# A change to a kernel

A Trainium2 kernel in raw Bass. Each change is traced through the code before it is run; then its result is given, and at the end why.

## The inputs

From the reference program:

~~~python
kernel_name = 'mk_conv_attn_hybrid_d2_conv_nchw384_r2_3d1904'
~~~

The reference program's inputs, by name, type and shape:

~~~text
x: float32 [16, 192, 32, 32]
L0_conv_ln_g: float32 [192, 32, 32]
L0_conv_ln_b: float32 [192, 32, 32]
L0_conv_wq_p: float32 [8, 24, 24]
L0_conv_bq_p: float32 [8, 24]
L0_conv_wq_d: float32 [192, 1, 3, 3]
L0_conv_bq_d: float32 [192]
L0_conv_wk_p: float32 [8, 24, 24]
L0_conv_bk_p: float32 [8, 24]
L0_conv_wk_d: float32 [192, 1, 3, 3]
L0_conv_bk_d: float32 [192]
L0_conv_wv_p: float32 [8, 24, 24]
L0_conv_bv_p: float32 [8, 24]
L0_conv_wv_d: float32 [192, 1, 3, 3]
L0_conv_bv_d: float32 [192]
L0_conv_alpha: float32 [8]
L0_conv_w_f: float32 [192, 192]
L0_conv_b_f: float32 [192]
L1_attn_W_qkv: float32 [576, 192]
L1_attn_W_proj: float32 [192, 192]
L1_attn_b_proj: float32 [192]
L1_ffn_gate_w: float32 [192, 4]
L1_ffn_gate_b: float32 [4]
L1_ffn_w1: float32 [4, 192, 768]
L1_ffn_b1: float32 [4, 768]
L1_ffn_w2: float32 [4, 768, 192]
L1_ffn_b2: float32 [4, 192]
~~~

## The kernel

This version passes the check below. Parts that the changes do not touch are left out, as marked.

~~~python
from contextlib import ExitStack
import concourse.bass as bass
from concourse import mybir
F32 = mybir.dt.float32
F32R = mybir.dt.float32r
BF16 = mybir.dt.bfloat16
I32 = mybir.dt.int32
U32 = mybir.dt.uint32
ALU = mybir.AluOpType
ACT = mybir.ActivationFunctionType
AX = mybir.AxisListType.X
NEG = -3.0e38
P = 128
BANK = 512
def hybrid_block_kernel(nc, x, ln_g, ln_b, conv_w, conv_bias_row, conv_taps, conv_bias, alpha_rows, w_f_t, b_f,
                        w_qkv_a, w_qkv_b, w_proj, w_proj_t, b_proj, gate_w_a, gate_w_b, gate_b, w1_a, w1_b, b1_t,
                        w2, b2, out):
    B, C, SH, SW = x.shape
# ... lines 19 to 34 left out
    E = gate_w_a.shape[1]
    HID = w1_a.shape[1] // E
    J = HID // P
# ... lines 38 to 42 left out
    NBLK = 2 * B * N // BANK + E - 1
    OPENED = 2 * N // BANK
    NT = NBLK * J
    W1L = HID
    WL = 4 * W1L + J * 2 * C
    BL = J + C
# ... lines 49 to 55 left out
    with ExitStack() as ctx:
        base = (nc.sbuf_base + 31) // 32 * 32
        place = [0]
        def at(name, shape, dt, offset):
            return nc.alloc_sbuf_tensor_at(name, shape, dt, offset=base + offset)
        def size(shape, dt):
            n = 1
            for s in shape[1:]:
                n *= s
            return (n * (2 if dt == BF16 else 4) + 31) // 32 * 32
        def sb(name, shape, dt=F32):
            t = at(name, shape, dt, place[0])
            place[0] += size(shape, dt)
            return t
        def sb_split(name, shape):
            hi = sb(name + "_hi", shape, F32R)
            src = at(name + "_src", shape, F32, place[0])
            lo = sb(name + "_lo", shape, F32R)
            return hi, lo, src
        w_all = sb("w_all", [P, E, WL], F32R)
        w_raw = at("w_raw", [P, E, WL], F32, 0)
# ... lines 77 to 81 left out
        assert 2 * PAIRS * RING + 2 * 4 * 2 * N <= place[0]
# ... lines 83 to 85 left out
        U = place[0]
        wconv = [sb(f"wconv{s}", [P, NH, CM]) for s in range(2)]
        wb_all = at("wb_all", [P, E, BL], F32, U)
        TAB = U + size([P, E, BL], F32)
        tab = at("tab", [1, NBLK + 1], I32, TAB)
        assert TAB + size([1, NBLK + 1], I32) <= place[0]
# ... lines 92 to 109 left out
        before = sb("before", [P, E, E])
# ... lines 111 to 132 left out
        xn = at("xn", [HALF, 2, N], F32, place[0])
        v_sb = at("v_sb", [P, NC, C], F32, place[0])
        place[0] += 4 * 2 * N
        book_at = place[0]
# ... lines 137 to 139 left out
        def book(name, shape):
            t = at(name, [P] + shape, F32, booked[0])
            booked[0] += size([P] + shape, F32)
            return t
        order_r, order_t, tab_f = book("order_r", [NBLK]), book("order_t", [NBLK]), book("tab_f", [NBLK])
        wide = book("wide", [NBLK, E])
        d_expert = book("d_expert", [E])
        assert booked[0] <= place[0]
        R_T = place[0]
        T0 = sb("T0_hi", [P, N], F32R)
        T1 = sb("T1", [P, N], F32R)
        T2 = sb("T2_lo", [P, N], F32R)
        mrow = [at(f"mrow{g}", [2 * len(GROUPS[g]), N], F32R, R_T + 4096 * g) for g in range(3)]
        R = place[0]
        K = 1024
        QS = at("QS", [P, H, N], F32R, R)
        qkt = at("qkt", [P, NC, 2, C], F32, R)
        xhat = at("xhat", [P, NC, 2 * P], F32, R)
        aTa = at("aTa", [P, N], F32, R)
        aTb = at("aTb", [CB, N], F32, R + 4 * K)
        xhat2 = at("xhat2", [P, NC, C], F32, R + 16 * K)
        routed_at = [R + 12 * K]
        def rt(name, shape):
            t = at(name, [P] + shape, F32, routed_at[0])
            routed_at[0] += size([P] + shape, F32)
            return t
        gs, gx, gate, chosen, rank = (rt(name, [NC, E]) for name in "gs gx gate chosen rank".split())
        gcmp, geq = rt("gcmp", [NC, E, E]), rt("geq", [NC, E, E])
        gsum, rowsum = rt("gsum", [NC, 4]), rt("rowsum", [E])
        cand, pick = rt("cand", [2, NC, E]), rt("pick", [2, NC])
        opened, seg = rt("opened", [E, NBLK // 2]), rt("seg", [8, E])
        assert routed_at[0] <= R + 16 * K
        attn_t = at("attn_t", [HALF, 2, HALF], F32, R + 22 * K)
        KS = at("KS", [P, H, N], F32R, R + 24 * K)
        qkve = [at(f"qkve{s}", [CM, N], F32, R + 34 * K + 4 * K * s) for s in range(2)]
        QKh = at("QKh", [P, 3, N], F32R, R + 48 * K)
        QKl = at("QKl", [P, 3, N], F32R, R + 60 * K)
        prod = [at(f"prod{n}", [P, NC, C], F32, R + (48, 62)[n] * K) for n in range(2)]
        unscaled = [at(f"unscaled{g}", [P, BANK], F32, R + (48 + 2 * g) * K) for g in range(2)]
        sums = [at(f"sums{g}", [P, BANK], F32, R + (52 + 2 * g) * K) for g in range(2)]
        vp = at("vp", [HALF, 2, N], F32, R + 54 * K)
        PT = at("PT", [P, 8, BANK], F32, R + 56 * K)
        A_END = R + 72 * K
        assert base + A_END <= nc.sbuf_usable_end, (base + A_END, nc.sbuf_usable_end)
        wp_src = [at(f"wp_src{i}", [P, C], F32, R + 65 * K + 768 * i) for i in range(4)]
        bp_src = at("bp_src", [P, 2], F32, R + 69 * K)
        bp_row = at("bp_row", [P, 2, P], F32, R + 70 * K)
        bpb = at("bpb", [P, C], F32, R + 71 * K)
        wtap = [at(f"wtap{s}", [P, NH, CM], F32, R + 54 * K + 3 * K * s) for s in range(2)]
        inside = at("inside", [1, XP], F32, R + 60 * K)
# ... lines 190 to 196 stand in the diff
        X2 = [sb(f"X2_lo{n}", [P, BANK], F32R) for n in range(2)]
        place[0] = max(place[0], R + 22 * K)
        g32 = sb("g32", [P, 2, BANK])
        g_hi = sb("g_hi", [P, 2, BANK], F32R)
        g_lo = sb("g_lo", [P, 2, BANK], F32R)
        y_sb2 = [sb(f"y_rows{n}", [P, TPC, C]) for n in range(2)]
        got = [sb(f"got{n}", [P, TPC, 2, C]) for n in range(2)]
        tt_sb = [sb(f"tokens{n}", [P, TPC, C]) for n in range(2)]
        outs_a = [sb(f"outs_a{n}", [P, BANK]) for n in range(2)]
        outs_b = [sb(f"outs_b{n}", [CB, BANK]) for n in range(2)]
        assert base + place[0] <= nc.sbuf_usable_end, (base + place[0], nc.sbuf_usable_end)
        ctx.enter_context(nc.sbuf_tensor("whole_map", [P, max(A_END, place[0]) // 4], F32))
        ps = ctx.enter_context(nc.psum_tensor("ps", [P, 8 * BANK], F32))
        def bank(b, n=1):
            return ps[:, b * BANK:(b + n) * BANK]
        def sem(name):
            return ctx.enter_context(nc.semaphore(name))
        def sems(text):
            return map(sem, text.split())
        conv_ps, qkT_ps, logit_ps, attnT_ps, mix_ps, y_ps = sems("conv_ps qkT_ps logit_ps attnT_ps mix_ps y_ps")
        lnT_ps, qk_ps, v_ps, s_ps, mT_ps, st_ps, p_used, o_ps, stat_ps, count_ps = sems(
            "lnT_ps qk_ps v_ps s_ps mT_ps st_ps p_used o_ps stat_ps count_ps")
        conv_sb, e_sb, mix_sb, T_hi, qk_hi, v_done, mrow_sb, p_sb, unscaled_sb, gexp_sb = sems(
            "conv_sb e_sb mix_sb T_hi qk_hi v_done mrow_sb p_sb unscaled_sb gexp_sb")
        chain, qkT_sb, lm_sb, attn_sb, attnT_sb, y_sb, veps, xhat_sb, T_lo, qk_lo, mx_sb, mneg_sb, at_sb, o_sb = sems(
            "chain qkT_sb lm_sb attn_sb attnT_sb y_sb veps xhat_sb T_lo qk_lo mx_sb mneg_sb at_sb o_sb")
        veps2, xhat2_sb, gsub, rowsum_sb, count_sb, slot_sb, table_sb = sems(
            "veps2 xhat2_sb gsub rowsum_sb count_sb slot_sb table_sb")
        xstat, img_veps, xg_sb, xn_sb, xn_flat, causal_sb, rstd_sb, rstd2_sb, tb_sb, img_rstd = sems(
            "xstat img_veps xg_sb xn_sb xn_flat causal_sb rstd_sb rstd2_sb tb_sb img_rstd")
        ring_ld = [sem(f"ring_ld{p}") for p in range(PAIRS)]
        v_dma = [sem(f"v_dma{p}") for p in range(2)]
        stack_ld = [sem(f"stack_ld{n}") for n in range(4)]
        m_ld = [[sem(f"m_ld{g}_{half}") for half in range(QC)] for g in range(len(GROUPS))]
        x_ld, scr_w, t_st, sent, cleared, dram_written = sems("x_ld scr_w t_st sent cleared dram_written")
        w_ld = {k: sem("w_ld_" + k) for k in "conv small proj qkv ln inside mask gate zero w1a w1b w2 bias".split()}
        setup_pool, inside_zero, setup_dve, setup_pe, w_split = sems("setup_pool inside_zero setup_dve setup_pe w_split")
# ... lines 234 to 242 stand in the diff
        tt_ld = [sem(f"tt_ld{n}") for n in range(2)]
        out_st = [sem(f"out_st{n}") for n in range(2)]
        block = ctx.enter_context(nc.Block())
        def interior(h):
            return xpad[:, h, 0:PW * (SH + 2)].rearrange("p (a b) -> p a b", b=PW)[:, 1:SH + 1, 1:SW + 1]
        def unpad_image(pool, i):
            pool.wait_ge(xn_sb, 2 * (i + 1))
            if i:
                pool.wait_ge(p_used, NS * i)
            for h in range(2):
                nc.gpsimd.tensor_copy(xn[:, h, :].rearrange("p (a b) -> p a b", b=SW), interior(h)).then_inc(xn_flat, 1)
        def last_opened(i):
            return min(OPENED * (i + 1) + E - 1, NBLK) - 1
        def load_image(sp, i):
            if i:
                sp.wait_ge(conv_ps, NH * i)
            sp.dma_start(x_sb[:, :, :], x[i].rearrange("(h p) a b -> p h (a b)", h=2)).then_inc(x_ld, 16)
        def load_windows(sp, i):
            sp.wait_ge(xn_sb, 2 * (i + 1))
            sp.dma_start(scratch.rearrange("(h p) l -> p h l", h=2), xpad[:, :, :]).then_inc(scr_w, 16)
            sp.wait_ge(scr_w, 16 * (i + 1))
            for p in range(PAIRS):
                for s, taps in enumerate(STACKS):
                    for j, tap in enumerate(taps):
                        src = scratch[2 * p * HC:2 * (p + 1) * HC, SHIFT[tap]:SHIFT[tap] + SL]
                        sp.dma_start(ring[p][s][HC * j:HC * (j + 1), :, :],
                                     src.rearrange("(h c) l -> c h l", c=HC)).then_inc(ring_ld[p], 16)
        def clear_blocks(sp, i):
            for r in range(last_opened(i - 1) + 1 if i else 0, last_opened(i) + 1):
                sp.dma_start(routed[BANK * r:BANK * (r + 1), :], zero_rows[:, :]).then_inc(cleared, 16)
        def average_mean(pe, i, at_bank):
            pe.wait_ge(xstat, 2 * i + 1)
            nc.tensor.matmul(bank(at_bank)[0:HALF, 0:1], ones_avg[:, :], pmv[:, 0:1], start=True, stop=True
                             ).then_inc(stat_ps, 1)
        def average_var(pe, i, at_bank):
            pe.wait_ge(xstat, 2 * i + 2)
            nc.tensor.matmul(bank(at_bank)[0:HALF, 1:2], ones_avg[:, :], img[:, 3:4], start=True, stop=True
                             ).then_inc(stat_ps, 1)
        def image_rstd(pool, i):
            pool.wait_ge(img_veps, i + 1)
            nc.gpsimd.tensor_tensor(img[:, 5:6], img[:, 4:5], minus_half[0:HALF, 0:1], ALU.pow).then_inc(img_rstd, 1)
        STEPS = [(g, c, kb) for g in range(len(GROUPS)) for c in range(QC) for kb in range(TPC * (c + 1))]
        NS = len(STEPS)
        DIAGONAL = [s for s, (g, c, kb) in enumerate(STEPS) if kb >= TPC * c]
        ND = len(DIAGONAL)
        def half_done(g, c):
            return max(s for s, (gg, cc, _) in enumerate(STEPS) if (gg, cc) == (g, c)) + 1
# ... lines 290 to 346 left out
        def wait_down(eng, n):
            if n % J == J - 1:
                eng.wait_ge(acc_ps, 2 * (n // J + 1))
            else:
                eng.wait_ge(down_ps, (J - 1) * (n // J) + n % J + 1)
# ... lines 352 to 360 left out
        def _(sp):
# ... lines 362 to 387 left out
            for s, taps in enumerate(STACKS):
                nt = len(taps)
                for j, tap in enumerate(taps):
                    sp.dma_start(wconv[s][HC * j:HC * (j + 1), :, :], conv_w).then_inc(w_ld["conv"], 16)
                    sp.dma_start(wtap[s][HC * j:HC * (j + 1), :, :],
                                 conv_taps[tap].partition_broadcast(HC)).then_inc(w_ld["conv"], 16)
                sp.dma_start(wconv[s][HC * nt:HC * nt + nt, :, :],
                             conv_bias_row.partition_broadcast(nt)).then_inc(w_ld["conv"], 16)
                sp.dma_start(wtap[s][HC * nt:HC * nt + nt, :, :],
                             conv_taps[taps[0]:taps[0] + nt]).then_inc(w_ld["conv"], 16)
            sp.dma_start(wqa_src[:, :], w_qkv_a).then_inc(w_ld["qkv"], 16)
            sp.dma_start(wqb_src[:, :], w_qkv_b).then_inc(w_ld["qkv"], 16)
            sp.wait_ge(dram_written, 16 * len(TAPS))
            for p in range(PAIRS):
                for s, taps in enumerate(STACKS):
                    nt = len(taps)
                    sp.dma_start(ring[p][s][HC * nt:HC * nt + nt, :, :],
                                 inside_taps[taps[0]:taps[0] + nt, :].unsqueeze(1).to_broadcast([nt, 2, SL])
                                 ).then_inc(w_ld["mask"], 16)
            load_windows(sp, 0)
            sp.wait_ge(w_ld["zero"], 16)
            clear_blocks(sp, 0)
            for i in range(B):
                if i:
                    sp.wait_ge(o_sb, NC * i)
                    sp.dma_start(tokens[i - 1], t_sb[:, :, :]).then_inc(t_st, 16)
                for h in range(NH):
                    sp.wait_ge(conv_sb, NH * i + h + 1)
                    sp.dma_start(vp[HC * (h % HPH):HC * (h % HPH + 1), h // HPH, :],
                                 qkve[h % 2][64:64 + HC, :]).then_inc(v_dma[h % 2], 16)
                def load_queries(j, first, end, signal):
                    for r, part in enumerate((QKh, QKl, QKh)):
                        sp.dma_start(QS[D * r:D * (r + 1), 2 * first + j:2 * end:2, :].bitcast(F32),
                                      part[D * j:D * (j + 1), first:end, :].bitcast(F32)).then_inc(signal, 16)
                def load_keys(j, first, end, signal):
                    for r, part in enumerate((QKh, QKh, QKl)):
                        sp.dma_start(KS[D * r:D * (r + 1), 2 * first + j:2 * end:2, :].bitcast(F32),
                                      part[64 + D * j:64 + D * (j + 1), first:end, :].bitcast(F32)).then_inc(signal, 16)
                sp.wait_ge(qk_lo, NQ * i + QK_ORDER.index((0, 1)) + 1)
                for j in range(2):
                    load_queries(j, 0, 1, stack_ld[j])
                    load_keys(j, 0, 1, stack_ld[j])
                sp.wait_ge(qk_lo, NQ * (i + 1))
                if i:
                    sp.wait_ge(sent, SENT * i)
                for j in range(2):
                    load_queries(j, 1, len(GROUPS), stack_ld[2 + j])
# ... lines 435 to 442 stand in the diff
                                     part.rearrange("p (e f) -> p e f", e=E)).then_inc(w_ld["w1" + "ab"[n]], 16)
                    for e in range(E):
                        sp.dma_start(w_raw[:, e, 4 * W1L:WL].rearrange("p (j r c) -> p j r c", r=2, c=C)[:, :, 1, :],
                                     w2[:, J * e:J * (e + 1), :]).then_inc(w_ld["w2"], 16)
                    sp.dma_start(wb_all[:, :, 0:J], b1_t.rearrange("p (e j) -> p e j", e=E)).then_inc(w_ld["bias"], 16)
                    sp.dma_start(wb_all[:, :, J:BL], b2.partition_broadcast(P)).then_inc(w_ld["bias"], 16)
            sp.wait_ge(o_sb, NC * B)
            sp.dma_start(tokens[B - 1], t_sb[:, :, :]).then_inc(t_st, 16)
            def load_block(r):
                if r >= 3:
                    sp.wait_ge(xT_ps, 2 * (r - 2))
                rows = routed[BANK * r:BANK * (r + 1), :].rearrange("(p k) c -> p k c", k=TPC)
                sp.dma_start(xgt[r % 3][:, :, 0:C], rows).then_inc(xgt_ld[r % 3], 16)
                sp.dma_start(xgt[r % 3][:, :, C:2 * P], rows[:, :, P:C]).then_inc(xgt_ld[r % 3], 16)
            def store_block(r):
                sp.wait_ge(yrow_sb, 2 * (r + 1))
                if r >= 2:
                    sp.wait_ge(yrow_st[r % 2], 16 * (r // 2))
                sp.dma_start(answers[BANK * r:BANK * (r + 1), :].rearrange("(p k) c -> p k c", k=TPC),
                             y_sb2[r % 2][:, :, :]).then_inc(yrow_st[r % 2], 16)
            def load_tokens(u):
                i, c = UNITS[u]
                if u >= 2:
                    sp.wait_ge(outT_ps, 2 * (u - 1))
                sp.dma_start(tt_sb[u % 2][:, :, :], tokens[i, :, TPC * c:TPC * (c + 1), :]).then_inc(tt_ld[u % 2], 16)
            def store_output(u):
                i, c = UNITS[u]
                o_img = out[i].rearrange("c a b -> c (a b)")[:, BANK * c:BANK * (c + 1)]
                sp.wait_ge(outs_sb, 2 * u + 1)
# ... lines 472 to 482 stand in the diff
                    store_block(r - 1)
                if r - 1 in UNIT_OF:
                    store_output(UNIT_OF[r - 1])
                if 1 <= r and r + 2 < NBLK:
                    load_block(r + 2)
            store_block(NBLK - 1)
            for u in range(len(UNITS)):
                if finish_block(u) >= NBLK:
                    load_tokens(u)
            for u in range(len(UNITS)):
                if finish_block(u) >= NBLK - 1:
                    store_output(u)
            for n in range(2):
                sp.wait_ge(out_st[n], 32 * len(UNITS) // 2)
            for n in range(2):
                sp.wait_ge(yrow_st[n], 16 * ((NBLK + 1 - n) // 2))
        @block.gpsimd
        def _(pool):
            g = nc.gpsimd
            g.memset(wconv[0][:, :, :], 0.0)
            g.memset(wconv[1][:, :, :], 0.0)
            g.memset(wtap[0][:, :, :], 0.0)
            g.memset(wtap[1][:, :, :], 0.0).then_inc(setup_pool, 1)
            g.memset(zeros[:, :], 0.0)
            g.memset(inside[:, :], 0.0).then_inc(inside_zero, 1)
            pool.wait_ge(inside_zero, 1)
            g.memset(inside[:, 0:PW * (SH + 2)].rearrange("p (a b) -> p a b", b=PW)[:, 1:SH + 1, 1:SW + 1], 1.0
                     ).then_inc(setup_pool, 1)
            g.memset(xpad[:, :, :], 0.0)
            g.memset(minus_half[:, :], -0.5)
            g.memset(ones_avg[:, :], 1.0 / HALF)
            g.memset(ones128[:, :], 1.0)
            g.memset(earlier[:, :], 1.0)
            g.memset(before[:, :, :], 0.0)
            g.memset(before_k[:, :, :], 0.0)
            g.memset(block_mask[:, :], 0.0)
            g.memset(ident[:, :], 0.0)
            g.memset(ident_bf[:, :], 0.0)
            g.memset(held[:, :], 0.0)
            g.memset(nblk[:, :, :], 0.0)
            g.memset(last_blk[:, :], 0.0)
            g.memset(total_b[:, :], 0.0)
            g.iota(opens[:, :], [[BANK, NBLK // 2]], base=0, channel_multiplier=0, allow_small_or_imprecise_dtypes=True)
            g.memset(keep_q[:, :], 0.0).then_inc(setup_pool, 1)
            pool.wait_ge(setup_pool, 3)
            for m in (ident, ident_bf):
                g.affine_select(out=m[:, :], in_=m[:, :], compare_op=ALU.not_equal, fill=1.0, base=0,
# ... lines 530 to 545 left out
            pool.wait_ge(setup_pool, 5)
            pool.wait_ge(img_rstd, 1)
            g.memset(KS[96:98, :, :].bitcast(F32), 1.0)
            g.iota(order_r[TP, :], [[1, NBLK]], base=0, channel_multiplier=0, allow_small_or_imprecise_dtypes=True)
            g.memset(d_expert[TP, 1:E], 1.0)
            g.memset(d_expert[TP, 0:1], float(1 - E))
            g.memset(tab_f[TP, :], float(E - 1)).then_inc(setup_pool, 1)
            pool.wait_ge(setup_pool, 6)
            def token_rstd(i, j):
                pool.wait_ge(veps, 2 * i + j + 1)
                ch = slice(TPC * j, TPC * (j + 1))
                g.tensor_tensor(rstd[:, 1, ch], rstd[:, 0, ch], minus_half[:, 0:TPC], ALU.pow).then_inc(rstd_sb, 1)
            def token_rstd2(i, j):
                pool.wait_ge(veps2, 2 * i + j + 1)
                ch = slice(TPC * j, TPC * (j + 1))
                g.tensor_tensor(rstd2[:, 1, ch], rstd2[:, 0, ch], minus_half[:, 0:TPC], ALU.pow).then_inc(rstd2_sb, 1)
            def no_later_keys(i, d):
                s = DIAGONAL[d]
                pool.wait_ge(p_sb, NS * i + s + 1)
                first = PT[:, 2 * (s % 4):2 * (s % 4) + 2, 0:P]
                g.affine_select(out=first, in_=first, compare_op=ALU.is_ge, fill=0.0, base=0,
                                pattern=[[0, 2], [1, P]], channel_multiplier=-1).then_inc(causal_sb, 1)
            def send(i):
                pool.wait_ge(xhat2_sb, NC * (i + 1))
                pool.wait_ge(slot_sb, i + 1)
                pool.wait_ge(cleared, 16 * (last_opened(i) + 1))
                for k in range(NC):
                    for a in range(2):
                        col = NC * i + k
                        g.indirect_dma_start(routed[:, :], bass.IndirectOffsetOnAxis(ap=slot[:, a, col:col + 1], axis=0),
                                             xhat2[:, k, :], None).then_inc(sent, 16)
            for i in range(B):
                unpad_image(pool, i)
                if i:
                    send(i - 1)
                token_rstd(i, 0)
                token_rstd(i, 1)
                pool.wait_ge(xhat_sb, NC * (i + 1))
                g.tensor_tensor(t_sb[:, :, :], t_sb[:, :, :],
                                b2p_bc[:, :].unsqueeze(1).to_broadcast([P, NC, C]), ALU.add).then_inc(tb_sb, 1)
                for d in range(ND):
                    no_later_keys(i, d)
                    if d == 11 and i + 1 < B:
                        image_rstd(pool, i + 1)
                token_rstd2(i, 0)
                token_rstd2(i, 1)
            send(B - 1)
            pool.wait_ge(w_split, 1)
# ... lines 594 to 605 stand in the diff
                              ).then_inc(bcur_sb, 1)
            def fetch(u):
                i, c = UNITS[u]
                last = last_opened(i)
                for n in range(2):
                    pool.wait_ge(yrow_st[n], 16 * ((last + 2 - n) // 2))
                if u >= 2:
                    pool.wait_ge(comb, 2 * TPC * (u - 1))
                for kk in range(TPC):
                    for a in range(2):
                        col = NC * i + TPC * c + kk
# ... lines 617 to 626 stand in the diff
                if finish_block(u) >= NBLK + 2:
                    fetch(u)
        @block.vector
        def _(dve):
            v = nc.vector
            links = [0]
            def link(ins):
                links[0] += 1
                ins.then_inc(chain, 1)
                dve.wait_ge(chain, links[0])
            def stats(i, q):
                if q == 0:
                    dve.wait_ge(x_ld, 16 * (i + 1))
                ins = v.bn_stats(pstat[:, q, :], x_sb[:, q // 2, BANK * (q % 2):BANK * (q % 2 + 1)])
                if q == 3:
                    link(ins)
            def partition_mean(i):
                v.bn_aggr(pmv[:, :], pstat[:, :, :]).then_inc(xstat, 1)
            def deviation(i, at_bank):
                dve.wait_ge(xstat, 2 * i + 1)
                dve.wait_ge(stat_ps, 2 * i + 1)
                link(v.tensor_copy(img[:, 0:1], bank(at_bank)[0:HALF, 0:1]))
                link(v.tensor_tensor(img[:, 1:2], pmv[:, 0:1], img[:, 0:1], ALU.subtract))
                link(v.tensor_tensor(img[:, 2:3], img[:, 1:2], img[:, 1:2], ALU.mult))
                v.tensor_tensor(img[:, 3:4], img[:, 2:3], pmv[:, 1:2], ALU.add).then_inc(xstat, 1)
            def variance(i, at_bank):
                dve.wait_ge(stat_ps, 2 * i + 2)
                v.tensor_scalar(img[:, 4:5], bank(at_bank)[0:HALF, 1:2], 1e-5, None, ALU.add).then_inc(img_veps, 1)
            def gain(i, h):
                if i == 0 and h == 0:
                    dve.wait_ge(w_ld["ln"], 32)
                v.scalar_tensor_tensor(out=x_sb[:, h, :], in0=x_sb[:, h, :], scalar=img[:, 0:1],
                                       in1=lng[:, h, :], op0=ALU.subtract, op1=ALU.mult).then_inc(xg_sb, 1)
            def shift(i, h):
                if h == 0:
                    dve.wait_ge(img_rstd, i + 1)
                    dve.wait_ge(xg_sb, 2 * (i + 1))
                    if i:
                        dve.wait_ge(xn_flat, 2 * i)
                        dve.wait_ge(scr_w, 16 * i)
                rows = lambda a: a.rearrange("p (a b) -> p a b", b=SW)
                v.scalar_tensor_tensor(out=interior(h), in0=rows(x_sb[:, h, :]), scalar=img[:, 5:6],
                                       in1=rows(lnb[:, h, :]), op0=ALU.mult, op1=ALU.add).then_inc(xn_sb, 1)
            for q in range(4):
                stats(0, q)
            partition_mean(0)
            dve.wait_ge(setup_pool, 5)
            v.tensor_copy(ident_r[:, :], ident[:, :]).then_inc(setup_dve, 1)
# ... lines 675 to 852 left out
            def open_blocks(i):
# ... lines 854 to 865 left out
                pairs = cand[:, 0, 0:E, :]
                link(v.tensor_tensor(pairs, before[:, :, :], opening.unsqueeze(1).to_broadcast([P, E, E]), ALU.mult))
                link(v.tensor_reduce(first, pairs, AX, ALU.add))
# ... lines 869 to 911 left out
            def finish_table():
                v.tensor_copy(tab[:, 0:NBLK], tab_f[TP, :]).then_inc(table_sb, 1)
# ... lines 914 to 936 left out
            for i in range(B):
# ... lines 938 to 966 left out
                if i + 1 == B:
                    for e in range(E):
                        for n in range(2):
                            splits.append((w_all[:, e, 2 * n * W1L:(2 * n + 1) * W1L],
                                           w_all[:, e, (2 * n + 1) * W1L:(2 * n + 2) * W1L],
                                           w_raw[:, e, (2 * n + 1) * W1L:(2 * n + 2) * W1L]))
                        both, raw = (w[:, e, 4 * W1L:WL].rearrange("p (j r c) -> p j r c", r=2, c=C)
                                     for w in (w_all, w_raw))
                        splits.append((both[:, :, 0, :], both[:, :, 1, :], raw[:, :, 1, :]))
                def split(n):
# ... lines 977 to 981 left out
                    else:
                        ins.then_inc(w_split, 1)
# ... lines 984 to 1014 left out
            def low_part(n):
                dve.wait_ge(gelu_sb, n + 1)
                v.tensor_tensor(g_lo[:, n % 2, :], g32[:, n % 2, :], g_hi[:, n % 2, :].bitcast(F32),
                                ALU.subtract).then_inc(lo_sb, 1)
            def low_x(r, half):
                dve.wait_ge(xT_hi, 2 * r + half + 1)
                if half == 0:
                    v.tensor_tensor(X2[r % 2][:, :], bank(LATE), X0[r % 2][:, :].bitcast(F32), ALU.subtract
                                    ).then_inc(xT_lo, 1)
                else:
                    v.tensor_tensor(X1[r % 2][64:P, :], bank(LATE)[64:P, :], X1[r % 2][64:P, :].bitcast(F32),
                                    ALU.subtract).then_inc(xT_lo, 1)
            def answer(r, pair):
                dve.wait_ge(acc_ps, 2 * r + pair + 1)
                if pair == 0:
                    dve.wait_ge(bcur_sb, r + 1)
                    if r >= 2:
                        dve.wait_ge(yrow_st[r % 2], 16 * (r // 2))
                for tt in (2 * pair, 2 * pair + 1):
                    v.tensor_tensor(y_sb2[r % 2][:, tt, :], bank(acc_bank(r, tt))[:, 0:C], bcur[r % 2][:, J:BL],
                                    ALU.add).then_inc(y_acc, 1)
                for tt in (2 * pair, 2 * pair + 1):
                    dve.wait_ge(y_acc, TPC * r + tt + 1)
                    ins = v.tensor_tensor(y_sb2[r % 2][:, tt, :], bank(acc_bank(r, tt))[:, C:2 * C],
                                          y_sb2[r % 2][:, tt, :], ALU.add)
                ins.then_inc(yrow_sb, 1)
# ... lines 1041 to 1054 left out
            for n in range(NT):
                r, j = n // J, n % J
# ... lines 1057 to 1063 left out
                if j == J - 1 and r + 1 in UNIT_OF:
# ... lines 1065 to 1076 left out
        def _(act):
# ... lines 1078 to 1158 left out
            def high_x(r, half):
                act.wait_ge(xT_ps, 2 * r + half + 1)
                if r >= 2:
                    act.wait_ge(up_ps, J * (r - 1))
                a.activation((X0, X1)[half][r % 2][:, :], bank(LATE), ACT.Copy).then_inc(xT_hi, 1)
# ... lines 1164 to 1171 left out
            for n in range(NT):
                r, j = n // J, n % J
                act.wait_ge(up_ps, n + 1)
                if j == 0:
                    act.wait_ge(bcur_sb, r + 1)
                if n >= 2:
                    wait_down(act, n - 2)
                    act.wait_ge(lo_sb, n - 1)
                b1 = bcur[r % 2][:, j:j + 1]
                a.activation(g32[:, n % 2, :], bank(n % 2), ACT.Gelu, bias=b1)
                a.activation(g_hi[:, n % 2, :], bank(n % 2), ACT.Gelu, bias=b1).then_inc(gelu_sb, 1)
# ... lines 1183 to 1195 left out
        def _(pe):
# ... lines 1197 to 1392 left out
                    if h == HPH + 1:
                        channel_products(i, 0)
                        if i:
                            counts(i - 1)
                    if h == HPH + 2:
                        attention_transpose(i, 0)
                    if h == HPH + 3:
                        mixing(i, 0)
                conv_transposes(i, NH - 1)
                channel_products(i, 1)
                pe.wait_ge(mix_sb, 2 * i + 1)
                pe.wait_ge(xn_flat, 2 * (i + 1))
                for p in range(2):
                    pe.wait_ge(v_dma[p], 16 * NH // 2 * (i + 1))
                for k in range(4):
                    input_and_first_heads(i, k)
                attention_transpose(i, 1)
                mixing(i, 1)
                pe.wait_ge(mix_sb, 2 * i + 2)
                for k in range(NC):
                    if k >= 4:
                        pe.wait_ge(y_sb, NC * i + k - 3)
                        input_and_first_heads(i, k)
                    last_heads(i, k)
                norm_transposes(i, 0)
                for n in range(QK_FIRST):
                    queries_keys(i, n)
                norm_transposes(i, 1)
                for n in range(QK_FIRST, NQ):
                    queries_keys(i, n)
                for k in range(NC):
                    values_of_tokens(i, k)
                pass1(i, schedule(i).before)
                pe.wait_ge(v_done, NC * (i + 1))
                if not i:
                    pe.wait_ge(setup_pool, 6)
                for s in range(NS + 1):
                    if s < NS:
                        scores(i, s)
                        pass1(i, schedule(i).at[s])
                    if s:
                        values(i, s - 1)
                    if s in (OUT_STEP, OUT_STEP + 1):
                        for k in range(2 * (s - OUT_STEP), 2 * (s - OUT_STEP) + 2):
                            output_projection(i, k)
                for k in range(TPC, NC):
                    output_projection(i, k)
# ... lines 1440 to 1445 stand in the diff
                    return
                kind, idx, part = LATE_USES[n - 1]
                if kind == "x":
                    pe.wait_ge(xT_lo, 2 * idx + part + 1)
                    pe.wait_ge(xT_hi, 2 * idx + part + 1)
                else:
                    pe.wait_ge(outs_sb, 2 * idx + part + 1)
            def x_transposes(r, half):
                late_free(("x", r, half))
                if half == 0:
                    pe.wait_ge(xgt_ld[r % 3], 32 * (r // 3 + 1))
                for tt in range(TPC):
                    last = t.transpose(bank(LATE)[:, P * tt:P * (tt + 1)], xgt[r % 3][:, tt, P * half:P * (half + 1)],
                                       ident[:, :])
                last.then_inc(xT_ps, 1)
            def out_transposes(u, part):
                late_free(("out", u, part))
                pe.wait_ge(comb, 2 * TPC * (u + 1))
                c0, rows = ((0, P), (P, CB))[part]
                for kk in range(TPC):
                    last = t.transpose(bank(LATE)[0:rows, P * kk:P * (kk + 1)], tt_sb[u % 2][:, kk, c0:c0 + rows],
                                       ident[:, :])
                last.then_inc(outT_ps, 1)
            def up(n):
                r, j = n // J, n % J
# ... lines 1471 to 1477 stand in the diff
                x0, x1, x2 = X0[r % 2], X1[r % 2], X2[r % 2]
                for m, (act_part, part) in enumerate(((x0, 0), (x0, 1), (x2, 0), (x1, 2), (x1, 3))):
# ... lines 1480 to 1488 stand in the diff
                        if j == 0:
                            pos = TPC * r + tt - 5
                            if pos >= 0:
                                pe.wait_ge(yrow_sb, 2 * (pos // TPC) + pos % TPC // 2 + 1)
                        t.matmul(bank(acc_bank(r, tt))[:, 0:2 * C], g_hi[:, n % 2, P * tt:P * (tt + 1)], w2j,
                                 start=j == 0, stop=False, skip_group_check=True)
                    if pair == 0:
                        pe.wait_ge(lo_sb, n + 1)
                    for tt in (2 * pair, 2 * pair + 1):
                        last = t.matmul(bank(acc_bank(r, tt))[:, 0:C], g_lo[:, n % 2, P * tt:P * (tt + 1)],
                                        w2j[:, 0:C], start=False, stop=j == J - 1, skip_group_check=True)
                    if j == J - 1:
                        last.then_inc(acc_ps, 1)
                    elif pair == 1:
                        last.then_inc(down_ps, 1)
            for half in range(2):
                x_transposes(0, half)
            up(0)
# ... lines 1507 to 1512 stand in the diff
                    x_transposes(r + 1, j // 3)
# ... lines 1514 to 1524 stand in the diff
                        out_transposes(u, part)
def kernel(**inputs):
    import numpy as np
    import concourse.bacc as bacc
    from concourse.bass_utils import run_bass_kernel_spmd
    a = {k: np.asarray(v) for k, v in inputs.items()}
    f = np.float32
    nh, hc = a["L0_conv_bq_p"].shape
    kinds = "qkv"
    def per_kind(parts):
        pad = np.zeros(parts[0].shape[:-1] + (32 - hc,), f)
        return np.ascontiguousarray(np.concatenate([parts[0], pad, parts[1], pad, parts[2]], axis=-1))
    conv_w = per_kind([a[f"L0_conv_w{k}_p"].transpose(2, 0, 1) for k in kinds])
    conv_bias_row = per_kind([a[f"L0_conv_b{k}_p"] for k in kinds])
    conv_taps = per_kind([a[f"L0_conv_w{k}_d"].reshape(nh, hc, 9).transpose(2, 0, 1) for k in kinds])
    conv_bias = np.ascontiguousarray(per_kind([a[f"L0_conv_b{k}_d"].reshape(nh, hc) for k in kinds]).T)
    alpha_rows = np.ascontiguousarray(np.repeat(a["L0_conv_alpha"], hc).reshape(2, -1).T)
    w = a["L1_attn_W_qkv"].reshape(6, 3, -1, a["L1_attn_W_qkv"].shape[1])
    c = w.shape[-1]
    k_, q_, v_ = (w[:, n].reshape(-1, c) for n in range(3))
    w_qkv = np.concatenate([part[64 * g:64 * (g + 1)] for g in range(3) for part in (q_, k_)] + [v_]).T
    def ab(m):
        return np.ascontiguousarray(m[:128]), np.ascontiguousarray(np.concatenate([m[128:], m[128:]]))
    w_qkv_a, w_qkv_b = ab(w_qkv)
    gate_a, gate_b2 = ab(a["L1_ffn_gate_w"])
    w1_a, w1_b = ab(a["L1_ffn_w1"].transpose(1, 0, 2).reshape(c, -1))
    e, hid, _ = a["L1_ffn_w2"].shape
    arrays = {
        "x": a["x"], "ln_g": a["L0_conv_ln_g"], "ln_b": a["L0_conv_ln_b"],
        "conv_w": conv_w, "conv_bias_row": conv_bias_row, "conv_taps": conv_taps, "conv_bias": conv_bias,
        "alpha_rows": alpha_rows, "w_f_t": a["L0_conv_w_f"].T, "b_f": a["L0_conv_b_f"],
        "w_qkv_a": w_qkv_a, "w_qkv_b": w_qkv_b,
        "w_proj": a["L1_attn_W_proj"], "w_proj_t": a["L1_attn_W_proj"].T, "b_proj": a["L1_attn_b_proj"],
        "gate_w_a": gate_a, "gate_w_b": gate_b2, "gate_b": a["L1_ffn_gate_b"],
        "w1_a": w1_a, "w1_b": w1_b, "b1_t": a["L1_ffn_b1"].reshape(e * hid // 128, 128).T,
        "w2": a["L1_ffn_w2"].reshape(e * hid // 128, 128, c).transpose(1, 0, 2), "b2": a["L1_ffn_b2"],
    }
    arrays = {k: np.ascontiguousarray(v) for k, v in arrays.items()}
    nc = bacc.Bacc("TRN2", target_bir_lowering=False, num_devices=1, dynamic_dma_scratch_size=1024)
    aps = [nc.dram_tensor(k, v.shape, mybir.dt.from_np(v.dtype), kind="ExternalInput").ap() for k, v in arrays.items()]
    out = nc.dram_tensor("out", a["x"].shape, F32, kind="ExternalOutput").ap()
    hybrid_block_kernel(nc, *aps, out)
    r = run_bass_kernel_spmd(nc, [arrays], core_ids=[0])
    return r.results[0]["out"]
~~~

## The check

Each version is built for the chip and then run in the instruction-level simulator with its race detector on. The run must end, and the outputs must be finite and agree with the reference within bounds. A version can fail by a data race, a semaphore race, a deadlock, NaN or inf, wrong values, a read of memory that it has not written, or a refusal by the build. The simulator fills memory that was never written with NaN and refuses most reads of bytes that still belong to an earlier tile.

## Change 1, to the kernel above

~~~diff
--- before.py
+++ after.py
@@ -190,7 +190,7 @@
         zeros = at("zeros", [P, TPC * C], F32, R + 48 * K)
         place[0] = TAB + size([1, NBLK + 1], I32)
         bcur = [sb(f"bcur{n}", [P, BL]) for n in range(2)]
-        cur = [sb(f"cur{n}", [P, WL], F32R) for n in range(2)]
+        cur = [sb(f"cur{n}", [P, 4 * W1L], F32R) for n in range(2)]
         xgt = [sb(f"xgt{n}", [P, TPC, 2 * P]) for n in range(3)]
         X0 = [sb(f"X0_hi{n}", [P, BANK], F32R) for n in range(2)]
         X1 = [sb(f"X1_{n}", [P, BANK], F32R) for n in range(2)]
@@ -234,9 +234,10 @@
         RING_LOADS = 16 * len(TAPS)
         STACK_LOADS = 16 * 6
         SENT = 16 * 2 * NC
-        cur_sb, bcur_sb, xT_ps, xT_hi, xT_lo, up_ps, gelu_sb, lo_sb, down_ps, acc_ps, y_acc, yrow_sb = sems(
-            "cur_sb bcur_sb xT_ps xT_hi xT_lo up_ps gelu_sb lo_sb down_ps acc_ps y_acc yrow_sb")
+        bcur_sb, xT_ps, xT_hi, xT_lo, up_ps, gelu_sb, lo_sb, down_ps, acc_ps, y_acc, yrow_sb = sems(
+            "bcur_sb xT_ps xT_hi xT_lo up_ps gelu_sb lo_sb down_ps acc_ps y_acc yrow_sb")
         outT_ps, outs_sb, comb = sems("outT_ps outs_sb comb")
+        cur_ld = [sem(f"cur_ld{n}") for n in range(2)]
         xgt_ld = [sem(f"xgt_ld{n}") for n in range(3)]
         yrow_st = [sem(f"yrow_st{n}") for n in range(2)]
         got_ld = [sem(f"got_ld{n}") for n in range(2)]
@@ -435,8 +436,8 @@
                     load_keys(j, 1, len(GROUPS), stack_ld[2 + j])
                 if i + 1 < B:
                     load_image(sp, i + 1)
+                    clear_blocks(sp, i + 1)
                     load_windows(sp, i + 1)
-                    clear_blocks(sp, i + 1)
                 else:
                     for n, part in enumerate((w1_a, w1_b)):
                         sp.dma_start(w_raw[:, :, (2 * n + 1) * W1L:(2 * n + 2) * W1L],
@@ -472,11 +473,22 @@
                 sp.dma_start(o_img[0:P, :], outs_a[u % 2][:, :]).then_inc(out_st[u % 2], 16)
                 sp.wait_ge(outs_sb, 2 * u + 2)
                 sp.dma_start(o_img[P:C, :], outs_b[u % 2][:, :]).then_inc(out_st[u % 2], 16)
+            def load_weights(r):
+                expert = sp.value_load(tab[0:1, r:r + 1], min_val=0, max_val=E - 1)
+                if r >= 2:
+                    sp.wait_ge(up_ps, J * (r - 1))
+                sp.dma_start(cur[r % 2][:, :].bitcast(F32), w_raw[:, bass.ds(expert, 1), 0:4 * W1L].rearrange(
+                    "p e f -> p (e f)")).then_inc(cur_ld[r % 2], 16)
             sp.wait_ge(t_st, 16 * B)
+            sp.wait_ge(w_split, 1)
+            sp.wait_ge(table_sb, 1)
+            load_weights(0)
             sp.wait_ge(sent, SENT * B)
             for r in range(3):
                 load_block(r)
             for r in range(NBLK):
+                if r + 1 < NBLK:
+                    load_weights(r + 1)
                 if r + 1 in UNIT_OF:
                     load_tokens(UNIT_OF[r + 1])
                 if r:
@@ -594,12 +606,8 @@
             pool.wait_ge(w_ld["bias"], 32)
             pool.wait_ge(t_st, 16 * B)
             pool.wait_ge(table_sb, 1)
-            def copy_weights(r):
+            def copy_biases(r):
                 expert = pool.value_load(tab[0:1, r:r + 1], min_val=0, max_val=E - 1)
-                if r >= 2:
-                    pool.wait_ge(acc_ps, 2 * (r - 1))
-                g.tensor_copy(cur[r % 2][:, :], w_all[:, bass.ds(expert, 1), :].rearrange("p e f -> p (e f)")
-                              ).then_inc(cur_sb, 1)
                 if r >= 2:
                     pool.wait_ge(yrow_sb, 2 * (r - 1))
                 g.tensor_copy(bcur[r % 2][:, :], wb_all[:, bass.ds(expert, 1), :].rearrange("p e f -> p (e f)")
@@ -617,10 +625,10 @@
                         g.indirect_dma_start(got[u % 2][:, kk, a, :], None, answers[0:BANK * (last + 1), :],
                                              bass.IndirectOffsetOnAxis(ap=slot[:, a, col:col + 1], axis=0)
                                              ).then_inc(got_ld[u % 2], 16)
-            copy_weights(0)
+            copy_biases(0)
             for r in range(NBLK):
                 if r + 1 < NBLK:
-                    copy_weights(r + 1)
+                    copy_biases(r + 1)
                 if r + 2 in UNIT_OF:
                     fetch(UNIT_OF[r + 2])
             for u in range(len(UNITS)):
@@ -1440,6 +1448,8 @@
             counts(B - 1)
             pe.wait_ge(o_sb, NC * B)
             pe.wait_ge(count_sb, B)
+            pe.wait_ge(w_split, 1)
+            pe.wait_ge(table_sb, 1)
             def late_free(use):
                 n = LATE_USES.index(use)
                 if not n:
@@ -1471,7 +1481,7 @@
                 if n >= 2:
                     pe.wait_ge(gelu_sb, n - 1)
                 if j == 0:
-                    pe.wait_ge(cur_sb, r + 1)
+                    pe.wait_ge(cur_ld[r % 2], 16 * (r // 2 + 1))
                     pe.wait_ge(xT_hi, 2 * (r + 1))
                     pe.wait_ge(xT_lo, 2 * (r + 1))
                 w = cur[r % 2]
@@ -1480,9 +1490,10 @@
                     last = t.matmul(bank(n % 2), w[:, W1L * part + P * j:W1L * part + P * (j + 1)], act_part[:, :],
                                     start=m == 0, stop=m == 4)
                 last.then_inc(up_ps, 1)
-            def down(n, pairs):
+            def down(n, pairs, expert):
                 r, j = n // J, n % J
-                w2j = cur[r % 2][:, 4 * W1L + 2 * C * j:4 * W1L + 2 * C * (j + 1)]
+                w2j = w_all[:, bass.ds(expert, 1), 4 * W1L + 2 * C * j:4 * W1L + 2 * C * (j + 1)].rearrange(
+                    "p e f -> p (e f)")
                 pe.wait_ge(gelu_sb, n + 1)
                 for pair in pairs:
                     for tt in (2 * pair, 2 * pair + 1):
@@ -1507,6 +1518,8 @@
             for n in range(NT):
                 r, j = n // J, n % J
                 begins = r > 0 and j == 0
+                if j == 0:
+                    expert = pe.value_load(tab[0:1, r:r + 1], min_val=0, max_val=E - 1)
                 if n + 1 < NT and not (r > 0 and j == 1):
                     up(n + 1)
                 if j in (1, 3) and r + 1 < NBLK:
@@ -1514,11 +1527,11 @@
                 if j in (4, 5) and r in UNIT_OF:
                     out_transposes(UNIT_OF[r], j - 4)
                 if begins:
-                    down(n, [0])
+                    down(n, [0], expert)
                     up(n + 2)
-                    down(n, [1])
+                    down(n, [1], expert)
                 else:
-                    down(n, [0, 1])
+                    down(n, [0, 1], expert)
             for u in range(len(UNITS)):
                 if finish_block(u) >= NBLK:
                     for part in range(2):
~~~

### Trace

1. The diff, in order.
 - `cur` shrinks from `[P, WL]` to `[P, 4 * W1L]`, and the buffers placed right after it (`xgt`, `X0`, `X1`, `X2`) move down.
 - Semaphore `cur_sb` goes; `cur_ld[0..1]` come.
 - `clear_blocks(sp, i + 1)` moves ahead of `load_windows(sp, i + 1)`.
 - SP gains `load_weights`, with `value_load` of `tab`, a DMA from `w_raw` into `cur`, waits on `w_split` and `table_sb`, and one call per trip.
 - Pool loses the weight copy and its `acc_ps` wait; the bias copy stays.
 - PE gains waits on `w_split` and `table_sb`, and `up` waits on `cur_ld`.
 - `down` reads `w_all` at a register offset, with `expert` from a PE `value_load` once per block.

2. Sizes. `load_image` and `interior` give 1024 positions (NC = 8, TPC = 4, QC = 2). C is 192 (P + CB, CB = 64). `x_transposes(r + 1, j // 3)` with j in (1, 3) and `j in (4, 5)` fit J = 6, so HID = W1L = 768. WL = 3072 + 2304 = 5376 elements. Each `cur` drops from 21504 to 12288 bytes, 18432 bytes less for the pair. Space only shrinks.

3. Does any reader of `cur` still reach past 3072 columns? `up` reads `W1L * part + P * j` to `+P`, with part at most 3 and j at most 5: 2304 + 768 = 3072. The second-layer columns start at `4 * W1L` and are now taken from `w_all`. The range closes exactly.

4. Does the DMA carry the right bytes? `w_raw` and `w_all` both sit at offset 0 with shape `[P, E, WL]`, one typed F32 and one F32R. After the splits these bytes hold hi and lo parts, which the old Pool copy also took. The source `w_raw[:, ds(expert,1), 0:4*W1L]` is one run of 12288 bytes per partition over 128 partitions. Partitions come from dim 0, as the Trainium skill on SBUF requires. Sixteen engines get 8 rows each, far from the descriptor limit. Source and destination are both F32 after `.bitcast(F32)`, so there is no cast, which the DMA page reserves for GpSimd.

5. Who writes those bytes before the first load? The splits increment `w_split` once at the end (`ins.then_inc(w_split, 1)`). SP waits `w_split >= 1` before `load_weights(0)`. PE waits it too before any `down`. The body of `split` is left out, but the removed Pool copy relied on this same single count for all of `w_all`.

6. `tab` is written by `v.tensor_copy(tab[:, 0:NBLK], ...)` with `table_sb`. SP waits `table_sb >= 1` before its first `value_load`; PE waits it ahead of its loop. `tab` ends at TAB plus its size, and `bcur` starts after that, so no phase B buffer covers it. `wb_all` ends at TAB. The value is bounded by 0 and E-1, so both register-indexed operands stay inside `w_all`.

7. Reuse of `cur`. For r = 2, SP waits `up_ps >= 6`: all six `up` calls of block 0 complete. They are the only readers of `cur[0]`, since `down` no longer reads it. For r = 3 it is 12, covering block 1; in general J(r-1) covers blocks 0 to r-2. Dropping the `acc_ps` wait is therefore justified.

8. `cur_ld` counts. Block 0: `cur_ld[0] >= 16`; block 1: `cur_ld[1] >= 16`; block 2: `cur_ld[0] >= 32`. The block 2 load starts only after block 0's ups, and those ran after `cur_ld[0]` was 16. So one DMA per semaphore is in flight, as the DMA page advises. No partial count from a later load can meet an earlier wait.

9. Can the new SP wait close a cycle? In trip r, `load_weights(r + 1)` waits `up_ps >= J*r`, the ups of block r-1. Those need x transposes of block r-1, whose rows were loaded by trip r-3 or before the loop. Their weights were loaded in trip r-2. They also pass x transposes of block r at j = 1 and 3, whose rows come from `load_block(r)` in trip r-2.
 The last up of block r-1 is issued at j = 4 ahead of `out_transposes` there. Out transposes of block r-2 need tokens loaded in trip r-3. Their output buffers need stores of two units earlier, which SP issued in earlier trips if units occupy distinct blocks. Later in the same trip, `store_block(r - 1)` waits `yrow_sb >= 2r`, which itself needs all downs of block r-1, and hence its ups. The new wait is weaker than one already met in that trip.

10. Token loads of trip r now follow that wait. The vector engine combines `UNIT_OF[r+1]` at block r, j = J-1. The wait names only block r-1, so the load is not behind its own consumer. Trip 0 has `load_weights(1)` with no reuse wait. The last trip skips it.

11. Does SP write `cur` over phase A bytes still in use? `cur[0]` starts where it did, and `cur[1]` ends lower. The old writer waited `w_split`, the biases, `t_st`, `table_sb`, and also followed `send(B-1)`, with its `slot_sb` and `xhat2_sb` waits. SP waits `t_st >= 16*B`, `w_split` and `table_sb`. The table depends on the counts, which depend on the routed choices of the last image and so on `xhat2`. Whether the slot arithmetic stands before the table on the vector engine is in lines left out, and so are the buffers right after `wconv`. The printed scratch of routing (`opened`, `seg`, `cand`) lies at R + 12 K to R + 16 K. T0, T1 and T2 (12 KiB), `xn` (8 KiB) and the bookkeeping area stand between `wconv` and R. `cur` ends about 29 KiB past U, far under R + 12 K. No printed line shows an overlap with a live reader.

12. Moved buffers. `xgt` is first written after `sent >= SENT * B`. X0, X1 and X2 are written after `xT_ps`, behind those loads. `g32` and later ones keep `max(place[0], R + 22 * K)`, above `xhat2`, and their writers also follow `sent`. The send DMAs read `xhat2`, and `sent` covers them.

13. The moved `clear_blocks`. Image i+1 clears blocks from `last_opened(i) + 1`, which `send(i)` does not address. Is `cleared` exposed to later increments? `send(i)` waits 16*(last_opened(i)+1), and the next clears could add while older ones are unfinished. The old place had no wait on `cleared` either, which alone proves nothing. The older clears precede the image's `v_dma` and `stack_ld` loads. `load_image(i+1)` before the new place waits `conv_ps >= NH*(i+1)`. This is no proof of completion, so a small risk remains. Issuing clears before windows delays only the latter, and no printed clear waits on the windows.

14. PE operands. `w2j` is the moving operand, 384 F32R columns from SBUF at a register offset, with output `bank[:, 0:2*C]` of 384 words, within a bank. The `g_lo` matmul uses its first 192. `expert` is loaded at j = 0 before `down` of that block; the early `up(n + 2)` uses no expert. Concurrent DMA reads and PE reads of `w_all` do not conflict, as nothing writes it any more.

15. Bias copies keep their `yrow_sb` reuse wait. The ACT readers of `bcur[r-2]` precede the downs that the answers need. ACT and DVE still wait `bcur_sb`.

16. Weighing. No certain fault appears. The remaining doubts are the unseen slot order against the earlier write into `cur`, and the clear counts. The riskiest new access is the DMA into `cur[r % 2]`, closed by `sp.wait_ge(up_ps, J * (r - 1))` with `cur_ld[r % 2]` on the reader side. The forecast is a pass.

Verdict before the run: it passes the check (chance of passing: 77 in 100).

### Result

The version read memory that it had not written, or went out of bounds.

~~~text
RuntimeError: Attempt to read data for sbuf tensor w_raw_50 (id: 7) accessed memory that's potentially conflicting with
  - w_all_49 (line 60, 
~~~

## Trying a fix

The message refuses a read made through `w_raw_50` (id 7), because its bytes potentially conflict with `w_all_49`, a tensor reported at line 60; the rest is cut off. Line 60 is probably the allocation in the helper `at`. Both names cover offset 0 with shape `[P, E, WL]`. The loads fill the low-part columns through `w_raw`, then the splits write the high and low columns of `w_all` over the same bytes. From then on these bytes belong to `w_all`. SP waits `w_split`, and only then does `load_weights` read `w_raw`, the source line that the change introduced. Step 4 compared addresses and missed ownership. The wait is sound. A repair must name `w_all` and keep F32 on both DMA sides, as this needs no cast. Reloading the bytes through `w_raw` would destroy the split; PE's `down` already reads `w_all`.

~~~diff
--- before.py
+++ after.py
@@ -478,6 +478,6 @@
                 if r >= 2:
                     sp.wait_ge(up_ps, J * (r - 1))
-                sp.dma_start(cur[r % 2][:, :].bitcast(F32), w_raw[:, bass.ds(expert, 1), 0:4 * W1L].rearrange(
-                    "p e f -> p (e f)")).then_inc(cur_ld[r % 2], 16)
+                sp.dma_start(cur[r % 2][:, :].bitcast(F32), w_all[:, bass.ds(expert, 1), 0:4 * W1L].rearrange(
+                    "p e f -> p (e f)").bitcast(F32)).then_inc(cur_ld[r % 2], 16)
             sp.wait_ge(t_st, 16 * B)
             sp.wait_ge(w_split, 1)
~~~

The DMA now reads the same 12288 bytes per partition through their last writer, and the F32 view avoids a cast. Space, counts and waits stay as they are. Two risks remain: `bitcast` on an operand with a register offset, and the moved `clear_blocks`, which no longer follows the `scr_w` wait that stood between one image's clears and the next, so a semaphore race on `cleared` may be hidden. Neither is certain, so a pass is more likely. Chance of passing: 72 in 100.

The patched version passed the check.

The run confirms that reading through `w_all`, viewed as F32, satisfies the check. It also passes with the shorter layout and the moved `clear_blocks`, so the forecast's possible race on `cleared` was not reported. The patch only quiets the check: the DMA reads the same bytes after the same waits. It gives up no overlap and no part of the change. No other printed place needs mending. The patched version was not run on a chip.

## Why change 1 failed

For most reads, the simulator lets bytes shared by two tensors be read only under the name that last wrote them. The rule comes from the message and from the check's ban on reading bytes that belong to another tile. Before the change the Pool copy read `w_all`, the name under which the splits write, so the question of ownership never arose.

On a chip the addresses are identical and SP waits `w_split` first, so this read would likely return the split weights: only the checker objects. That is not run.

The trace in hindsight. Step 4 went wrong. It went from the shared offset 0 to "these bytes hold hi and lo parts, which the old Pool copy also took." The old copy took them from `w_all`; the name was never checked against the writers. Step 5 asked who writes the bytes and answered with `w_split`, an order, not an owner. The printed `splits.append` lists two `w_all` views and then a `w_raw` view; the writing lines of `split` are left out, so that the two `w_all` views are its destinations is inferred.

Step 13's doubt about `cleared` did not show: the patched version keeps that order and passes. Step 12's moved buffers are borne out too, since the patched version keeps the shorter layout. Step 9 ends on a misreading of order that has no part in this failure: `store_block(r - 1)` stands after `load_weights(r + 1)` in the trip, so its `yrow_sb` wait is not "already met" when the new wait runs. Step 16 named the write into `cur[r % 2]` as the riskiest access, while the refused access was that same DMA's read of `w_raw`.

To carry over. When a change moves a read onto one of two tensors laid over the same bytes, check that the last writers used that same name; a semaphore that orders the writes does not satisfy the simulator's ownership check.
